# A change to a kernel

A Trainium2 kernel in Tile. Each change is traced through the code before it is run; then its result is given, and at the end why.

## The inputs

From the reference program:

~~~python
kernel_name = 'mk_seq_preln_d1_jaxref_r4_7d0c1f'
~~~

The reference program's inputs, by name, type and shape:

~~~text
L0_attn_dense: float32 [4, 1024, 256]
L0_attn_adj_rows: int32 [32768]
L0_attn_adj_cols: int32 [32768]
L0_attn_adj_vals: float32 [32768]
L0_attn_wq: float32 [256, 64]
L0_attn_wk: float32 [256, 64]
L0_attn_wv_w: float32 [256, 256]
L0_attn_wv_b: float32 [256]
L0_attn_qkv_w: float32 [256, 1536]
L0_attn_out_w: float32 [512, 256]
L0_attn_out_b: float32 [256]
L0_attn_conv_w: float32 [8, 1, 33, 1]
L0_ffn_Wr: float32 [8, 256]
L0_ffn_W1: float32 [8, 1024, 256]
L0_ffn_W2: float32 [8, 256, 1024]
L0_ffn_W3: float32 [8, 1024, 256]
~~~

## The kernel

This version passes the check below. Parts that the changes do not touch are left out, as marked.

~~~python
from contextlib import ExitStack
import concourse.bass as bass
import concourse.tile as tile
from concourse import bass_isa, mybir
from concourse.masks import make_identity
from concourse._compat import with_exitstack
F32 = mybir.dt.float32
BF16 = mybir.dt.bfloat16
I32 = mybir.dt.int32
AF = mybir.ActivationFunctionType
ALU = mybir.AluOpType
AX = mybir.AxisListType
PSUM = bass.MemoryType.PSUM
DRAM = bass.MemoryType.DRAM
P = 128
B, N, D = 4, 1024, 256
NT = N // P
KD = D // P
H, DH, M = 8, 64, 64
NP = H // 2
GL = P // (N // M)
CK = 33
CW = P + CK - 1
E = 32768
EC = E // P
CC = 88
EG = 8
DQ = 64
PL = 2
REST = 4
KB = 22
NX, FF = 8, 1024
NF = FF // P
NR = NX - 1
REG = B * N
NS = B * N // P + NR
SP = 64
ROWS = NR * REG + 8 * P
PINV = 6
EPS = 1e-5
@with_exitstack
def tile_kernel(
    ctx: ExitStack,
    tc: tile.TileContext,
    dense: bass.AP,
    adj_rows: bass.AP,
    adj_cols: bass.AP,
    adj_vals: bass.AP,
    wq: bass.AP,
    wk: bass.AP,
    wv_w: bass.AP,
    wv_b: bass.AP,
    qkv_w: bass.AP,
    out_w: bass.AP,
    out_b: bass.AP,
    conv_rev: bass.AP,
    wr_t: bass.AP,
    w1_t: bass.AP,
    w2_t: bass.AP,
    w3_t: bass.AP,
    out: bass.AP,
):
    nc = tc.nc
    mm = nc.tensor.matmul
    def pool(name, bufs=1, **kw):
        return tc.tile_pool(name=name, bufs=bufs, **kw)
    const = ctx.enter_context(pool("const"))
    main = ctx.enter_context(pool("main", 8))
    dram = ctx.enter_context(pool("dram", space=DRAM))
    dense_v = dense.rearrange("b (t p) d -> p t b d", p=P)
    out_v = out.rearrange("b (t p) d -> p t b d", p=P)
    x = []
    for t in range(NT):
        xt = main.tile([P, B, D], F32, tag="x", name=f"x{t}")
        nc.sync.dma_start(out=xt, in_=dense_v[:, t])
        x.append(xt)
    ident = const.tile([P, P], F32, name="ident")
    make_identity(nc, ident)
    eps = const.tile([P, 1], F32, name="eps")
    nc.gpsimd.memset(eps, EPS)
    ones = const.tile([P, P], F32, name="ones")
    nc.gpsimd.memset(ones, 1.0)
    iota_i = const.tile([P, P], I32, name="iota_i")
    nc.gpsimd.iota(iota_i, pattern=[[1, P]], base=0, channel_multiplier=0)
    iota = const.tile([P, P], F32, name="iota")
    nc.vector.tensor_copy(iota, iota_i)
    desc = const.tile([P, NX - 1], F32, name="desc")
    nc.vector.tensor_scalar(desc, iota[:, : NX - 1], -1.0, float(NX - 1), ALU.mult, ALU.add)
    identb = const.tile([P, P], BF16, name="identb")
    nc.vector.tensor_copy(identb, ident)
    def norm_stats(xt, t, what):
        mv = main.tile([P, B, 2], F32, tag="mv", name=f"mv{what}{t}", bufs=2)
        for b in range(B):
            st = main.tile([P, 6], F32, tag="st", name=f"st{what}{t}_{b}", bufs=4)
            nc.vector.bn_stats(st, xt[:, b, :])
            nc.vector.bn_aggr(mv[:, b, :], st)
        rstd = main.tile([P, B], F32, tag="rstd" + what, name=f"rstd{what}{t}")
        nmr = main.tile([P, B], F32, tag="nmr" + what, name=f"nmr{what}{t}")
        std = main.tile([P, B], F32, tag="std", name=f"std{what}{t}", bufs=2)
        nc.scalar.activation(std, mv[:, :, 1], AF.Sqrt, bias=eps)
        nc.vector.reciprocal(rstd, std)
        nc.vector.scalar_tensor_tensor(nmr, mv[:, :, 0], -1.0, rstd, ALU.mult, ALU.mult)
        return rstd, nmr
    def evac(i, dst, src, scale=None):
        if i % 2:
            if scale is None:
                nc.scalar.copy(dst, src)
            else:
                nc.scalar.activation(dst, src, AF.Copy, scale=scale)
        elif scale is None:
            nc.vector.tensor_copy(dst, src)
        else:
            nc.vector.tensor_scalar_mul(dst, src, scale)
    stats, scattered = [], []
    xg = const.tile([P, NT, D], F32, name="xg")
    a_d = [dram.tile([N * N, 1], F32, name=f"a_d{i}") for i in range(PL)]
    k_d = dram.tile([N, DQ], F32, name="k_d")
    conv_d = dram.tile([H, P * (CW + 1)], F32, name="conv_d")
    edges_end = ctx.enter_context(ExitStack())
    ed = edges_end.enter_context(pool("edges"))
    row_lo = ed.tile([P, EC], BF16, name="row_lo")
    row_hi = ed.tile([P, EC], BF16, name="row_hi")
    last3 = ed.tile([P, 3, EC], BF16, name="last3")
    lastv = ed.tile([P, NT], F32, name="lastv")
    good = ed.tile([P, NT], F32, name="good")
    qn = ed.tile([P, NT, DQ], F32, name="qn")
    kn = ed.tile([P, NT, DQ], F32, name="kn")
    keys = [ed.tile([P, EC], F32, name=f"key{i}") for i in range(3)]
    packed = [ed.tile([P, CC], F32, name=f"packed{i}") for i in range(3)]
    cell = ed.tile([P, CC], I32, name="cell")
    pval = ed.tile([P, CC], F32, name="pval")
    most = ed.tile([P, 1], F32, name="most")
    over = ed.tile([P, 1], I32, name="over")
    one_lo = ed.tile([P, CC // 4, 32, 4], BF16, name="one_lo")
    one_hi = ed.tile([P, 32, CC], BF16, name="one_hi")
    def split3(dst, src, tmp):
        for i in range(3):
            nc.vector.tensor_copy(dst(i), src)
            if i < 2:
                nc.vector.tensor_tensor(tmp, src, dst(i), ALU.subtract)
                src = tmp
    def edge_keys(et, rows_i, cols_i, vals):
        def wide(name, dt=F32):
            return et.tile([P, EC], dt, name=name, bufs=1)
        place, rf, rin = wide("place", I32), wide("rf"), wide("rin")
        nc.vector.tensor_scalar(place, rows_i, P - 1, None, ALU.bitwise_and)
        nc.vector.tensor_copy(row_lo, place)
# ... lines 148 to 160 left out
        n = et.tile([P, 1], F32, name="n")
# ... lines 162 to 166 left out
        nc.vector.tensor_scalar(mask, rin, -1.0, None, ALU.mult)
        what = rows_i
        nc.vector.scalar_tensor_tensor(what, cf, float(N), rf, ALU.mult, ALU.add)
        for i, key in enumerate(keys):
            if i:
                bits = vals.bitcast(I32)
                if i == 1:
                    nc.vector.tensor_scalar(
                        what, bits, 16, 0xFFFF, ALU.arith_shift_right, ALU.bitwise_and
                    )
                else:
                    nc.vector.tensor_scalar(what, bits, 0xFFFF, None, ALU.bitwise_and)
            nc.vector.tensor_tensor(what, what, place, ALU.bitwise_or)
            nc.vector.tensor_tensor(key.bitcast(I32), what, mask, ALU.bitwise_and)
        nc.vector.tensor_tensor(neg, neg, vals, ALU.mult)
        split3(lambda i: last3[:, i], neg, neg)
    def pick(keys, to):
        for key, s in zip(keys, to):
            nc.vector.max(s, key)
            nc.vector.match_replace(key, s, key, 0.0)
    def value(val, picked, b):
        _, b1, b2 = (s.bitcast(I32) for s in picked)
        nc.vector.tensor_scalar(b, b1, 0xFFFF, 16, ALU.bitwise_and, ALU.logical_shift_left)
        nc.vector.tensor_scalar(val.bitcast(I32), b2, 0xFFFF, None, ALU.bitwise_and)
        nc.vector.tensor_tensor(val.bitcast(I32), val.bitcast(I32), b, ALU.bitwise_or)
    def edge_pack(et, cs):
        w = cs.stop - cs.start
        b, none = et.tile([P, w], I32, name="pb"), et.tile([P, w], F32, name="none")
        first = packed[0][:, cs]
        nc.vector.tensor_scalar(none, first, 0.0, float(N * N), ALU.is_equal, ALU.mult)
        nc.vector.tensor_scalar(b, first.bitcast(I32), N * N - 1, None, ALU.bitwise_and)
        nc.vector.tensor_tensor(cell[:, cs], b, none, ALU.add)
        value(pval[:, cs], [s[:, cs] for s in packed], b)
        for i in range(cs.start, cs.stop):
# ... lines 201 to 206 left out
            if i and i % REST == 0:
                tc.add_manual_dep(
# ... lines 209 to 213 left out
    def edge_hots(et):
        lo, hi = et.tile([P, CC], BF16, name="lo5"), et.tile([P, CC], BF16, name="hi5")
        b = et.tile([P, CC], I32, name="hb")
        none = et.tile([P, CC], F32, name="hnone")
# ... lines 218 to 234 left out
    def edge_last(et, ps, gs):
        for g in gs:
            cs = slice(g * 16, g * 16 + 16)
            oh = et.tile([P, P, 16], BF16, tag="ohl", name=f"ohl{g}")
# ... lines 239 to 241 left out
            hi = et.tile([P, NT, 16], BF16, tag="hil", name=f"hil{g}")
# ... lines 243 to 246 left out
            rt = et.tile([P, 3, NT, 16], BF16, tag="rtl", name=f"rtl{g}")
# ... lines 248 to 252 left out
            pb = ps.tile([P, 512], F32, tag="ps", name=f"pl3_{g}")
# ... lines 254 to 257 left out
            if g:
                add = et.tile([P, NT], F32, tag="ladd", name=f"ladd{g}", bufs=2)
# ... lines 260 to 263 left out
    iota_x = ed.tile([P, P, 16], BF16, name="iota_x")
    nc.vector.tensor_copy(iota_x, iota.unsqueeze(2).to_broadcast([P, P, 16]))
    with ExitStack() as at:
# ... lines 267 to 273 left out
        rows_i = ap.tile([P, EC], I32, name="rows_i", bufs=1)
        cols_i = ap.tile([P, EC], I32, name="cols_i", bufs=1)
        vals = ap.tile([P, EC], F32, name="vals", bufs=1)
        for dst, src in ((rows_i, adj_rows), (cols_i, adj_cols), (vals, adj_vals)):
            nc.scalar.dma_start(out=dst, in_=src.rearrange("(p c) -> p c", c=EC))
        edge_keys(ap, rows_i, cols_i, vals)
        wqkv = hw.tile([P, KD, 3 * H * DH], F32, name="wqkv")
        nc.scalar.dma_start(out=wqkv, in_=qkv_w.rearrange("(k p) f -> p k f", p=P))
        wo = wp.tile([P, NP, D], F32, name="wo")
        nc.scalar.dma_start(out=wo, in_=out_w.rearrange("(c p) d -> p c d", p=P))
        wv_sb = const.tile([P, KD, D], F32, name="wv_sb")
        nc.scalar.dma_start(out=wv_sb, in_=wv_w.rearrange("(k p) d -> p k d", p=P))
        wvb = const.tile([P, D], F32, name="wvb")
        nc.scalar.dma_start(out=wvb, in_=wv_b.partition_broadcast(P))
        outb = const.tile([P, D], F32, name="outb")
        nc.scalar.dma_start(out=outb, in_=out_b.partition_broadcast(P))
        wr_sb = const.tile([P, KD, NX], F32, name="wr_sb")
        nc.scalar.dma_start(out=wr_sb, in_=wr_t.rearrange("(k p) e -> p k e", p=P))
        zero = ap.tile([P, N // 2], F32, name="zero", bufs=1)
# ... lines 293 to 308 left out
        band = wp.tile([P, H, CW], F32, name="band")
# ... lines 310 to 312 left out
        jbd = wp.tile([P, P], F32, name="jbd")
# ... lines 314 to 317 left out
        for c in (7, 15, 13):
            idc[c] = wp.tile([P, P], F32, name=f"id{c}")
            nc.gpsimd.tensor_scalar(idc[c], ident, float(c), None, ALU.mult)
        qbd = hw.tile([P, NP, B, P], F32, name="qbd")
        kbd = hw.tile([P, NP, P], F32, name="kbd")
        xbd = wp.tile([P, NP, P], F32, name="xbd")
        bbd = wp.tile([P, NP, P], F32, name="bbd")
        for z in (qbd, kbd, xbd, bbd):
            nc.gpsimd.memset(z, 0.0)
        d0T = hw.tile([P, KD, N], F32, name="d0T")
        klt = ap.tile([P, NP, B, M], F32, name="klt", bufs=1)
        pT = ap.tile([P, KD, B, M], F32, name="pT", bufs=1)
        rounds = [range(t * CC // 8 // NT, (t + 1) * CC // 8 // NT) for t in range(NT)]
        halves = {5: slice(0, 48), CC // 8 - 1: slice(48, CC)}
        for t in range(NT):
# ... lines 333 to 338 left out
            dt = ap.tile([P, B, D], F32, tag="dt", name=f"dt{t}")
# ... lines 340 to 344 left out
            tt = ap.tile([P, KD, B, P], F32, tag="tt", name=f"dT{t}")
            for k in range(KD):
                pt = ps.tile([P, B, P], F32, tag="ps", name=f"ptr{t}_{k}")
# ... lines 348 to 356 left out
        L = N // M
        for c in range(NP):
            pl = ps.tile([P, 2, B * M], F32, tag="ps", name=f"pl{c}")
# ... lines 360 to 371 left out
        a2 = ap.tile([P, B * NP, M], F32, name="a2", bufs=1)
        rsum = wp.tile([P, B * NP], F32, name="rsum")
        for h2 in range(2):
            pa2 = ps.tile([P, 8, M], F32, tag="ps", name=f"pa2_{h2}")
# ... lines 376 to 378 left out
            mx = ap.tile([P, 8], F32, tag="mx", name=f"mx2_{h2}")
# ... lines 380 to 383 left out
            sm = ap.tile([P, 8], F32, tag="sm", name=f"sm2_{h2}")
# ... lines 385 to 388 left out
        pcs = psw.tile([P, 2, 512], F32, tag="wide", name="pcs")
# ... lines 390 to 393 left out
        rc = wp.tile([P, 2], F32, name="rc")
        nc.vector.tensor_reduce(rc[:, 0:1], rsum, AX.X, ALU.max)
        nc.vector.tensor_reduce(rc[:, 1:2], pcs, AX.XY, ALU.max)
        rcm = wp.tile([P, 2], F32, name="rcm")
        nc.gpsimd.partition_all_reduce(rcm, rc, P, bass_isa.ReduceOp.max)
        isc = wp.tile([P, 1], F32, name="isc")
# ... lines 400 to 407 left out
        def zt(tag, name):
            return (ap if tag == "zT" else hp).tile([P, NP, P], F32, tag=tag, name=name)
        xT = wp.tile([P, NP, P], F32, name="xT")
        pxt = psz.tile([P, NP, P], F32, tag="pz", name="pxt")
# ... lines 412 to 417 left out
        def prod(name, lhsT, rhs):
            pz = psz.tile([P, NP, P], F32, tag="pz", name=name)
            for c in range(NP):
                mm(pz[:, c, :], lhsT=lhsT[:, c, :], rhs=rhs[:, c, :], start=True, stop=True)
            return pz
        def less(dst, c, pz):
            nc.vector.scalar_tensor_tensor(
                dst, pz, -1.0, idc[c].unsqueeze(1).to_broadcast([P, NP, P]), ALU.mult, ALU.add
            )
# ... lines 427 to 441 left out
        v = wp.tile([P, NT, H * DH], F32, name="v")
        for s in range(NT):
            pv = ps.tile([P, 512], F32, tag="ps", name=f"pv{s}")
# ... lines 445 to 450 left out
        for c in range(NP):
            qT = hp.tile([P, N], F32, tag="qT", name=f"qT{c}")
            kT = hp.tile([P, N], F32, tag="kT", name=f"kT{c}", bufs=1)
            for i, dst in ((0, qT), (1, kT)):
                f0 = i * H * DH + c * P
                for n2 in range(2):
                    pq = ps.tile([P, 512], F32, tag="ps", name=f"pq{c}_{i}_{n2}")
# ... lines 458 to 462 left out
            p3 = psw.tile([P, N], F32, tag="wide", name=f"p3_{c}")
# ... lines 464 to 466 left out
            mx3 = hp.tile([P, 1], F32, tag="mx3", name=f"mx3_{c}")
            nc.vector.tensor_reduce(mx3, p3, AX.X, ALU.max, negate=True)
            e3 = hp.tile([P, N], F32, tag="e3", name=f"e3_{c}", bufs=1)
            s3 = hp.tile([P, 1], F32, tag="s3", name=f"s3_{c}")
            nc.scalar.activation(e3, p3, AF.Exp, bias=mx3, accum_out=s3)
            nc.vector.reciprocal(s3, s3)
            e3T = hp.tile([P, NT, P], F32, tag="e3T", name=f"e3T{c}", bufs=1)
            for n2 in range(2):
                pt = ps.tile([P, 4, P], F32, tag="ps", name=f"pt3_{c}_{n2}")
# ... lines 476 to 479 left out
            pb = ps.tile([P, P], F32, tag="ps", name=f"pb{c}")
# ... lines 481 to 486 left out
            at1 = ap.tile([P, N], F32, tag="a1T", name=f"a1T{c}", bufs=NP)
            a1T.append(at1)
            for n2 in range(2):
                p1 = ps.tile([P, 8, M], F32, tag="ps", name=f"p1_{c}_{n2}")
# ... lines 491 to 494 left out
                mx = hp.tile([P, 8], F32, tag="mx", name=f"mx1_{c}_{n2}")
                nc.vector.tensor_reduce(mx, p1, AX.X, ALU.max)
                a1 = hp.tile([P, 8, M], F32, tag="a1", name=f"a1_{c}_{n2}")
                nc.vector.tensor_tensor(a1, p1, mx.unsqueeze(2).to_broadcast([P, 8, M]), ALU.subtract)
                nc.scalar.activation(a1, a1, AF.Exp)
                sm = hp.tile([P, 8], F32, tag="sm", name=f"sm1_{c}_{n2}")
# ... lines 501 to 503 left out
                pt = ps.tile([P, 4, P], F32, tag="ps", name=f"pt1_{c}_{n2}")
# ... lines 505 to 517 left out
        for c in range(NP):
            ot = a1T[c]
            oT.append(ot)
            for n2 in range(2):
                lo, hi = n2 * 512, n2 * 512 + 512
                po = ps.tile([P, 512], F32, tag="ps", name=f"po{c}_{n2}")
                mm(po, lhsT=zb[:, c, :], rhs=a1T[c][:, lo:hi], start=True, stop=False)
                for j in range(2):
                    h = 2 * c + j
                    reach = []
                    for s in range(NT):
                        o0 = s * P - CK // 2
                        a, b = max(o0, lo), min(o0 + CW, hi)
                        if a < b:
                            reach.append((s, a, b, a - o0))
                    for n, (s, a, b, j0) in enumerate(reach):
                        mm(po[64 * j : 64 * j + 64, a - lo : b - lo],
                           lhsT=v[:, s, h * DH : (h + 1) * DH], rhs=band[:, h, j0 : j0 + b - a],
                           start=False, stop=(n == len(reach) - 1))
                evac(n2, ot[:, lo:hi], po)
        for t in range(NT):
            px = ps.tile([P, D], F32, tag="ps", name=f"px{t}")
# ... lines 540 to 543 left out
        wqk = ep.tile([P, KD, P], F32, name="wqk", bufs=1)
        nc.sync.dma_start(out=wqk[:, :, 0:64], in_=wq.rearrange("(k p) d -> p k d", p=P))
        nc.sync.dma_start(out=wqk[:, :, 64:128], in_=wk.rearrange("(k p) d -> p k d", p=P))
        e0T = ep.tile([P, KD, N], F32, name="e0T", bufs=1)
        for t in range(NT):
            rstd, nmr = stats[t]
            e0 = ep.tile([P, D], F32, tag="e0", name=f"e0_{t}", bufs=3)
            nc.vector.tensor_scalar(e0, x[t][:, 0, :], rstd[:, 0:1], nmr[:, 0:1], ALU.mult, ALU.add)
            nc.vector.tensor_tensor(e0, e0, xg[:, t, :], ALU.add)
            pt = ps.tile([P, 512], F32, tag="ps", name=f"pte{t}")[:, 0 : KD * P].rearrange(
# ... lines 554 to 558 left out
        for n2 in range(2):
            ts = slice(n2 * 4, n2 * 4 + 4)
            pq = ps.tile([P, 4, 2 * DQ], F32, tag="ps", name=f"pqk{n2}")
            for i in range(4):
# ... lines 563 to 566 left out
            nc.vector.tensor_scalar_mul(qn[:, ts], pq[:, :, 0:DQ], 0.125)
        nc.sync.dma_start(out=k_d.rearrange("(t p) d -> p t d", p=P), in_=kn)
        pce = ps.tile([P, 512], F32, tag="ps", name="pce")
        for i in range(CC):
            mm(pce[0:32, 0:32], lhsT=one_lo[:, i // 4, :, i % 4], rhs=one_hi[:, :, i],
               start=(i == 0), stop=(i == CC - 1))
        spread = ep.tile([32, 4, P], F32, name="spread", bufs=1)
# ... lines 574 to 578 left out
        edges = wp.tile([32, NT, 4], F32, name="edges")
        nc.vector.tensor_copy(edges.rearrange("p t h -> p (t h)"), pce[0:32, 0:32])
        pn = ps.tile([P, 512], F32, tag="ps", name="pn")
        for h in range(4):
            mm(pn[:, 0:NT], lhsT=spread[:, h, :], rhs=edges[:, :, h], start=(h == 0), stop=False)
        onesb = wp.tile([P, 1], BF16, name="onesb")
        nc.vector.memset(onesb, 1.0)
        av = []
        for c in range(NT):
            av.append(late.tile([P, N], F32, tag="T", name=f"av{c}"))
            for i in range(PL):
                ac = ep.tile([P, N], F32, tag="ac", name=f"ac{c}_{i}") if i else av[c]
                nc.sync.dma_start(out=ac, in_=a_v[i][:, c])
                nz = ep.tile([P, NT, P], BF16, tag="nz", name=f"nz{c}_{i}")
                nc.vector.tensor_scalar(
# ... lines 594 to 600 left out
            for t in range(NT):
                mm(pn[:, t : t + 1], lhsT=nz[:, t, :], rhs=onesb,
                   start=False, stop=(c == NT - 1 and t == NT - 1))
        nc.vector.tensor_scalar(good, pn[:, 0:NT], -0.5, None, ALU.is_gt)
        bad = wp.tile([P, NT], BF16, name="bad")
        nc.vector.tensor_scalar(bad, pn[:, 0:NT], -0.5, None, ALU.is_lt)
        fan = ep.tile([P, 4, 32, 4], BF16, name="fan", bufs=1)
# ... lines 608 to 610 left out
        ptab = ps.tile([P, 512], F32, tag="ps", name="ptab")[:, 0:32].rearrange(
# ... lines 612 to 616 left out
        lane_i = wp.tile([P, 1], I32, name="lane_i")
        nc.gpsimd.iota(lane_i, pattern=[[1, 1]], base=0, channel_multiplier=1)
        nc.vector.tensor_scalar(lane_i, lane_i, 3, None, ALU.bitwise_and)
        lane = wp.tile([P, 1], F32, name="lane")
        nc.vector.tensor_copy(lane, lane_i)
        col4 = wp.tile([P, 4], F32, name="col4")
        nc.vector.tensor_scalar(col4, iota[:, 0:4], lane, None, ALU.is_equal)
        table = ep.tile([P, 4, 32], BF16, name="table", bufs=1)
# ... lines 625 to 628 left out
        lo_t = ep.tile([P, CC // 4, P], BF16, name="lo_t", bufs=1)
        for g in range(0, CC // 4, 8):
            n = min(8, CC // 4 - g)
            pt = ps.tile([P, 8, P], BF16, tag="ps", name=f"plo{g}")
# ... lines 633 to 637 left out
        hit = ep.tile([P, CC], F32, name="hit", bufs=1)
        for g in range(0, CC, 16):
            n = min(16, CC - g)
            pk = ps.tile([P, 16, 32], F32, tag="ps", name=f"pk{g}")
# ... lines 642 to 645 left out
            hx = ep.tile([P, 16, 32], F32, tag="hx", name=f"hx{g}")
# ... lines 647 to 651 left out
        nbad = wp.tile([P, 1], F32, name="nbad")
        nc.vector.tensor_reduce(nbad, hit, AX.X, ALU.add)
        worst = wp.tile([P, 1], F32, name="worst")
# ... lines 655 to 657 left out
        taken = ep.tile([P, CC], I32, name="taken", bufs=1)
        nc.vector.tensor_scalar(taken, hit, -1.0, None, ALU.mult)
        for s3 in packed:
            b = s3.bitcast(I32)
            nc.vector.tensor_tensor(b, b, taken, ALU.bitwise_and)
    rc_ = ctx.enter_context(pool("r", side="right"))
    wpool = ctx.enter_context(pool("w", 2, side="right"))
    ph = ctx.enter_context(pool("ph", 4, space=PSUM))
    po_ = ctx.enter_context(pool("po", 2, space=PSUM))
    pm = ctx.enter_context(pool("pm", 2, space=PSUM))
    latest = [None]
    def load_expert(e, name):
        return load_up(e, name) + (load_down(e, name),)
    def load_up(e, name):
        w1 = wpool.tile([P, KD, FF], F32, tag="w1", name=f"w1_{name}")
        w3 = wpool.tile([P, KD, FF], F32, tag="w3", name=f"w3_{name}")
        for dst, src in ((w1, w1_t), (w3, w3_t)):
            latest[0] = nc.sync.dma_start(
                out=dst, in_=src[e, :, :].rearrange("o (k p) f -> p (o k) f", p=P)
            ).ins
        return w1, w3
    def load_down(e, name):
        w2 = wpool.tile([P, NF, D], F32, tag="w2", name=f"w2_{name}")
        latest[0] = nc.sync.dma_start(
            out=w2, in_=w2_t[e, :, :].rearrange("o (f p) d -> p (o f) d", p=P)
        ).ins
        return w2
    meta_d = dram.tile([ROWS, 4], F32, name="meta_d")
    y_d = dram.tile([B * N, D], F32, name="y_d")
    r_d = dram.tile([B * N, D], F32, name="r_d")
    low = rc_.tile([P, P], F32, name="low")
# ... lines 689 to 693 left out
    tok = rc_.tile([P, NT * B], F32, name="tok")
    own = rc_.tile([P, 1], F32, name="own")
    start = rc_.tile([P, NR], F32, name="start")
    nc.vector.tensor_scalar(start, iota[:, 0:NR], float(REG), None, ALU.mult)
    alpha = const.tile([P, NT], F32, name="alpha")
    nalpha = const.tile([P, NT], F32, name="nalpha")
    val = [None] * NT
    def turned(pl, xt, name):
        tt = pl.tile([P, KD, B, P], F32, tag="tt", name=f"tv{name}", bufs=1)
        for k in range(KD):
            pt = pm.tile([P, B, P], F32, tag="pm", name=f"ptv{name}_{k}")
            for b in range(B):
                nc.tensor.transpose(pt[:, b, :], xt[:, b, k * P : (k + 1) * P], ident)
            evac(k, tt[:, k], pt)
        return tt
    def values(t, tt, ps, tag):
        vt = late.tile([P, B, D], F32, tag="T", name=f"val{t}")
        val[t] = vt
        for b2 in range(2):
            bs = slice(2 * b2, 2 * b2 + 2)
            pv = ps.tile([P, 2, D], F32, tag=tag, name=f"pval{t}_{b2}")
            for i in range(2):
# ... lines 716 to 721 left out
    with ExitStack() as tl:
        sp = tl.enter_context(pool("s", 2))
        tok_i = sp.tile([P, NT * B], I32, name="tok_i", bufs=1)
        nc.gpsimd.iota(tok_i, pattern=[[P, NT], [N, B]], base=0, channel_multiplier=1)
        nc.vector.tensor_copy(tok, tok_i)
        own_i = sp.tile([P, 1], I32, name="own_i", bufs=1)
        nc.gpsimd.iota(own_i, pattern=[[1, 1]], base=0, channel_multiplier=1)
        nc.vector.tensor_copy(own, own_i)
        free = sp.tile([P, ROWS // P // 8, 4], F32, name="free", bufs=1)
        nc.gpsimd.memset(free, 0.0)
        nc.gpsimd.memset(free[:, :, 1:2], float(1 << 20))
        for rows in meta_d.rearrange("(q p c) w -> q p c w", q=8, p=P):
            nc.gpsimd.dma_start(out=rows, in_=free)
        w_all = load_expert(slice(0, 1), "a")
        def dot(dst, g):
            m = sp.tile([P, NT, DQ], F32, tag="m", name="m")
            nc.vector.tensor_tensor(m, g, qn, ALU.mult)
            nc.vector.tensor_reduce(dst, m, AX.X, ALU.add)
        def direct(keys, name, acc, first, last):
            def some(what, dt=F32):
                return sp.tile([P, EG], dt, tag="d" + what, name=f"d{what}{name}")
            picked = [some(f"p{i}") for i in range(3)]
            pick(keys, picked)
            b0 = picked[0].bitcast(I32)
            b, col, dv, lo, hi = some("b", I32), some("c", I32), some("v"), some("l"), some("h")
            nc.vector.tensor_scalar(col, b0, 10, N - 1, ALU.logical_shift_right, ALU.bitwise_and)
            kg = sp.tile([P, EG, DQ], F32, tag="kg", name=f"kg{name}")
            for i in range(EG):
                nc.gpsimd.indirect_dma_start(
                    out=kg[:, i, :], out_offset=None, in_=k_d,
                    in_offset=bass.IndirectOffsetOnAxis(ap=col[:, i : i + 1], axis=0),
                )
            value(dv, picked, b)
            nc.vector.tensor_scalar(b, b0, P - 1, None, ALU.bitwise_and)
            nc.vector.tensor_copy(lo, b)
            nc.vector.tensor_scalar(b, b0, 7, NT - 1, ALU.logical_shift_right, ALU.bitwise_and)
            nc.vector.tensor_copy(hi, b)
            oh = sp.tile([P, EG, P], F32, tag="oh", name=f"oh{name}")
            shape = [P, EG, P]
            nc.vector.tensor_tensor(
                oh, lo.unsqueeze(2).to_broadcast(shape), iota.unsqueeze(1).to_broadcast(shape),
                ALU.is_equal,
            )
            hv = sp.tile([P, EG, NT], F32, tag="hv", name=f"hv{name}")
            shape = [P, EG, NT]
            nc.vector.tensor_tensor(
                hv, hi.unsqueeze(2).to_broadcast(shape),
                iota[:, 0:NT].unsqueeze(1).to_broadcast(shape), ALU.is_equal,
            )
            nc.vector.tensor_tensor(hv, hv, dv.unsqueeze(2).to_broadcast(shape), ALU.mult)
            for i in range(EG):
                kv = sp.tile([P, NT, DQ], F32, tag="kv", name=f"kv{name}_{i}")
# ... lines 774 to 778 left out
                mm(acc, lhsT=oh[:, i, :], rhs=kv,
                   start=(first and i == 0), stop=(last and i == EG - 1))
        ar = sp.tile([P, NT], F32, name="ar", bufs=1)
        term = sp.tile([P, NT], F32, name="term", bufs=1)
        lastk = sp.tile([P, P], F32, name="lastk", bufs=1)
        nc.vector.tensor_copy(lastk, ident[:, P - 1 : P].to_broadcast([P, P]))
        pg = ph.tile([P, NT, DQ], F32, tag="ph", name="pg")
        for c in range(NT):
            for t in range(NT):
                mm(pg[:, t, :], lhsT=av[c][:, t * P : (t + 1) * P], rhs=kn[:, c, :],
                   start=(c == 0 and t == 0), stop=(c == NT - 1 and t == NT - 1))
        pk = pm.tile([P, 512], F32, tag="pm", name="pkl")
        mm(pk[:, 0:DQ], lhsT=lastk, rhs=kn[:, NT - 1, :], start=True, stop=True)
# ... lines 792 to 796 left out
        pg = ph.tile([P, NT, DQ], F32, tag="ph", name="pg_bad")
# ... lines 798 to 800 left out
        for t in range(2):
            rstd, nmr = stats[t]
            ln = sp.tile([P, B, D], F32, tag="ln", name=f"ln{t}", bufs=1)
# ... lines 804 to 808 left out
            values(t, turned(sp, ln, f"e{t}"), ph, "ph")
        beyond = nc.values_load(over[0:1, 0:1], min_val=0, max_val=EC)
        with tc.If(beyond > 0):
            pg = ph.tile([P, NT, DQ], F32, tag="ph", name="pg_more")
            more = [packed] * (CC // EG - 1) + [keys] * ((EC - CC) // EG)
            for i, ks in enumerate(more):
                direct(ks, f"m{i}", pg, i == 0, i == len(more) - 1)
            dot(term, pg)
            nc.vector.tensor_tensor(ar, ar, term, ALU.add)
        am = sp.tile([P, 1], F32, name="am", bufs=1)
        nc.vector.tensor_reduce(am, ar, AX.X, ALU.max)
        amx = sp.tile([P, 1], F32, name="amx", bufs=1)
        nc.gpsimd.partition_all_reduce(amx, am, P, bass_isa.ReduceOp.max)
        nc.vector.tensor_scalar_mul(amx, amx, -1.0)
        asum = sp.tile([P, 1], F32, name="asum", bufs=1)
        nc.scalar.activation(alpha, ar, AF.Exp, bias=amx, accum_out=asum)
        pt = pm.tile([P, 512], F32, tag="pm", name="ptot")
        mm(pt[:, 0:1], lhsT=ones, rhs=asum, start=True, stop=True)
        rtot = sp.tile([P, 1], F32, name="rtot", bufs=1)
# ... lines 828 to 830 left out
    edges_end.close()
    hpool = ctx.enter_context(pool("h"))
    tp = ctx.enter_context(pool("t"))
    yT, gates = [None] * NT, [None] * NT
    run = [start]
    def place(t, sel, gate):
        seen = tp.tile([P, B + 1, NR], F32, tag="seen", name=f"seen{t}", bufs=2)
        pt = pm.tile([P, 512], F32, tag="pm", name=f"ppl{t}")
        w = B * NR
        sv = sel.rearrange("p b e -> p (b e)")
        mm(pt[:, 0:w], lhsT=low, rhs=sv, start=True, stop=True)
        mm(pt[:, w : 2 * w], lhsT=ones, rhs=sv, start=True, stop=True)
        before = pt[:, 0:w].rearrange("p (b e) -> p b e", b=B)
# ... lines 844 to 847 left out
        nxt = main.tile([P, NR], F32, tag="run", name=f"run{t}", bufs=2)
        nc.vector.tensor_copy(nxt, seen[:, B, :])
        run.append(nxt)
        at = tp.tile([P, B, NR], F32, tag="at", name=f"at{t}", bufs=2)
        nc.vector.tensor_tensor(at, before, seen[:, 0:B, :], ALU.add)
        nc.vector.tensor_tensor(at, at, sel, ALU.mult)
        pf = tp.tile([P, B], F32, tag="pf", name=f"pf{t}", bufs=2)
        nc.vector.tensor_reduce(pf, at, AX.X, ALU.add)
        pos = tp.tile([P, B], I32, tag="pos", name=f"pos{t}", bufs=2)
        nc.vector.tensor_copy(pos, pf)
        info = tp.tile([P, B, 4], F32, tag="info", name=f"info{t}", bufs=2)
        tv = tok[:, t * B : t * B + B].unsqueeze(2)
        nc.vector.tensor_copy(info[:, :, 0:1], tv)
        nc.vector.tensor_copy(info[:, :, 1:2], tv)
        nc.vector.tensor_copy(info[:, :, 2:3], gate)
        nc.vector.tensor_copy(info[:, :, 3:4], tv)
        for b in range(B):
            nc.gpsimd.indirect_dma_start(
                out=meta_d, out_offset=bass.IndirectOffsetOnAxis(ap=pos[:, b : b + 1], axis=0),
                in_=info[:, b, :], in_offset=None,
            )
    def prologue(t):
        rstd, nmr = stats[t]
        xt = x[t]
        enc = tp.tile([P, B, D], F32, tag="enc", name=f"enc{t}", bufs=2)
        sig = tp.tile([P, B, D], F32, tag="sig", name=f"sig{t}", bufs=2)
        u = tp.tile([P, B, D], F32, tag="u", name=f"u{t}", bufs=2)
        for b in range(B):
            nc.scalar.activation(
                enc[:, b, :], xt[:, b, :], AF.Identity, bias=nmr[:, b : b + 1], scale=rstd[:, b : b + 1]
            )
        if val[t] is None:
            values(t, turned(tp, enc, t), pm, "pm")
        nc.vector.tensor_tensor(
            enc, enc, xg[:, t, :].unsqueeze(1).to_broadcast([P, B, D]), ALU.add
        )
        for b2 in range(2):
            bs = slice(2 * b2, 2 * b2 + 2)
            nc.scalar.activation(sig[:, bs, :], val[t][:, bs, :], AF.Sigmoid, scale=nalpha[:, t : t + 1])
            nc.vector.scalar_tensor_tensor(
# ... lines 888 to 894 left out
        y = tp.tile([P, B, D], F32, tag="enc", name=f"y{t}", bufs=2)
        for b in range(B):
            nc.scalar.activation(
                y[:, b, :], xt[:, b, :], AF.Identity, bias=nmr2[:, b : b + 1], scale=rstd2[:, b : b + 1]
            )
        nc.sync.dma_start(out=y_d.rearrange("(b t p) d -> p t b d", b=B, p=P)[:, t], in_=y)
        yt = late.tile([P, KD, B, P], F32, tag="T", name=f"yT{t}")
        yT[t] = yt
        for k in range(KD):
            pt = pm.tile([P, B, P], F32, tag="pm", name=f"pty{t}_{k}")
# ... lines 905 to 907 left out
        plg = pm.tile([P, 512], F32, tag="pm", name=f"plg{t}")[:, 0 : B * NX].rearrange(
# ... lines 909 to 914 left out
        def small(name, w):
            return tp.tile([P, B, w], F32, tag=name, name=f"{name}{t}")
        def bc(a, w):
            return a.to_broadcast([P, B, w])
        mx, sm = small("gmx", 1), small("gsm", 1)
        p, eq, best = small("gp", NX), small("geq", NX - 1), small("gbest", 1)
# ... lines 921 to 936 left out
        g = main.tile([P, B, 1], F32, tag="gates", name=f"gates{t}")
# ... lines 938 to 940 left out
    def slots():
        def row(name, w=NR, dt=F32):
            return rc_.tile([P, w], dt, name=name)
        n, ni, ns, si, so = row("n"), row("ni", NR, I32), row("ns"), row("si"), row("so")
        nc.vector.tensor_tensor(n, run[-1], start, ALU.subtract)
        nc.vector.tensor_scalar(ni, n, float(P - 1), None, ALU.add)
        nc.vector.tensor_scalar(ni, ni, 7, None, ALU.arith_shift_right)
        nc.vector.tensor_copy(ns, ni)
        nc.vector.tensor_tensor_scan(si, ones[:, 0:NR], ns, 0.0, ALU.mult, ALU.add)
        nc.vector.tensor_tensor(so, si, ns, ALU.subtract)
        ge, ef, off, bf = row("ge"), row("ef", 1), row("off"), row("bf", 1)
        bi = row("bi", 1, I32)
        nc.vector.tensor_scalar(ge, so, own, None, ALU.is_le)
        nc.vector.tensor_reduce(ef, ge, AX.X, ALU.add)
        nc.vector.tensor_scalar(ef, ef, -1.0, None, ALU.add)
        nc.vector.tensor_scalar(ge, iota[:, 0:NR], ef, None, ALU.is_equal)
        nc.vector.scalar_tensor_tensor(off, start, 1.0 / P, so, ALU.mult, ALU.subtract)
        nc.vector.tensor_tensor(ge, ge, off, ALU.mult)
        nc.vector.tensor_reduce(bf, ge, AX.X, ALU.add)
        nc.vector.tensor_tensor(bf, bf, own, ALU.add)
        nc.vector.tensor_scalar(bf, bf, float(ROWS // P - 1), None, ALU.min)
        nc.vector.tensor_copy(bi, bf)
        mg = rc_.tile([SP, P, 4], F32, name="mg")
        nc.gpsimd.indirect_dma_start(
            out=mg.rearrange("s p w -> s (p w)"), out_offset=None,
            in_=meta_d.rearrange("(c p) w -> c (p w)", p=P),
            in_offset=bass.IndirectOffsetOnAxis(ap=bi[0:SP, :], axis=0),
        )
        gs = rc_.tile([P, NS, NR], F32, name="gs")
        shape = [P, NS, NR]
        nc.vector.tensor_tensor(
            gs, iota[:, 0:NS].unsqueeze(2).to_broadcast(shape),
            so.unsqueeze(1).to_broadcast(shape), ALU.is_ge,
        )
        es = row("es", NS)
        nc.vector.tensor_reduce(es, gs, AX.X, ALU.add)
        tab = row("tab", NS, I32)
        nc.vector.tensor_copy(tab, es)
        pt = pm.tile([P, 512], F32, tag="pm", name="pmg")
        for w in range(3):
            nc.tensor.transpose(pt[:, w * SP : (w + 1) * SP], mg[:, :, w], ident[0:SP, 0:SP])
        ids = rc_.tile([P, 2, SP], I32, name="ids")
        nc.vector.tensor_copy(ids.rearrange("p w s -> p (w s)"), pt[:, 0 : 2 * SP])
        gate = row("gate", SP)
        nc.scalar.copy(gate, pt[:, 2 * SP : 3 * SP])
        return tab, ids, gate
    def up(t, hs, fs):
        w1, w3, _ = w_all
        rhs = yT[t].rearrange("p k b n -> p k (b n)")
        for f in fs:
            pa = ph.tile([P, 512], F32, tag="ph", name=f"pa{t}_{f}")
            pb = ph.tile([P, 512], F32, tag="ph", name=f"pb{t}_{f}")
            for dst, w in ((pa, w1), (pb, w3)):
                for k in range(KD):
                    mm(dst, lhsT=w[:, k, f * P : (f + 1) * P], rhs=rhs[:, k, :],
                       start=(k == 0), stop=(k == KD - 1))
            sa = tp.tile([P, 512], F32, tag="sa", name=f"sa{t}_{f}", bufs=3)
            nc.scalar.activation(sa, pa, AF.Silu)
            ht = hpool.tile([P, 512], F32, tag="h", name=f"h{t}_{f}", bufs=12)
            nc.vector.tensor_tensor(ht, sa, pb, ALU.mult)
            hs.append(ht)
    def down(t, hs, w2):
        for b in range(B):
            po = po_.tile([P, D], F32, tag="po", name=f"po{t}_{b}")
            for f in range(NF):
                mm(po, lhsT=hs[f][:, b * P : (b + 1) * P], rhs=w2[:, f, :],
                   start=(f == 0), stop=(f == NF - 1))
            nc.vector.scalar_tensor_tensor(
                x[t][:, b, :], po, gates[t][:, b, :], x[t][:, b, :], ALU.mult, ALU.add
            )
    def finish(t):
        rt = tp.tile([P, B, D], F32, tag="u", name=f"r{t}", bufs=2)
        nc.sync.dma_start(out=rt, in_=r_d.rearrange("(b t p) d -> p t b d", b=B, p=P)[:, t])
        nc.vector.tensor_tensor(x[t], x[t], rt, ALU.add)
        nc.sync.dma_start(out=out_v[:, t], in_=x[t])
    def slot_expert(s):
        with tc.issue_after(latest[0]):
            return bass.ds(nc.sync.value_load(tab[0:1, s : s + 1], min_val=1, max_val=NR), 1)
    def slot_rows(s):
        ys = tp.tile([P, D], F32, tag="ys", name=f"ys{s}", bufs=4)
        nc.gpsimd.indirect_dma_start(
            out=ys, out_offset=None, in_=y_d,
            in_offset=bass.IndirectOffsetOnAxis(ap=ids[:, 0, s : s + 1], axis=0),
        )
        return ys
    def slot_in(s, ys):
        pt = pm.tile([P, KD, P], F32, tag="pm", name=f"pys{s}")
        for k in range(KD):
            nc.tensor.transpose(pt[:, k, :], ys[:, k * P : (k + 1) * P], ident)
        yst = tp.tile([P, KD, P], F32, tag="yst", name=f"yst{s}", bufs=2)
        evac(s, yst, pt)
        return yst
    def slot_up(s, w, yst, half):
        w1, w3 = w
        fs = slice(half * 512, half * 512 + 512)
        pa = ph.tile([P, 512], F32, tag="ph", name=f"sa{s}_{half}")
        pb = ph.tile([P, 512], F32, tag="ph", name=f"sb{s}_{half}")
        for dst, wt in ((pa, w1), (pb, w3)):
            for k in range(KD):
                mm(dst, lhsT=yst[:, k, :], rhs=wt[:, k, fs], start=(k == 0), stop=(k == KD - 1))
        sa = tp.tile([P, 512], F32, tag="sa", name=f"ssa{s}_{half}", bufs=3)
        nc.scalar.activation(sa, pa, AF.Silu)
        h = hpool.tile([P, 512], F32, tag="h", name=f"sh{s}_{half}", bufs=12)
        nc.vector.tensor_tensor(h, sa, pb, ALU.mult)
        return h
    def slot_turn(s, h, half):
        pt = pm.tile([P, 512], F32, tag="pm", name=f"pht{s}_{half}")
        for i in range(4):
            nc.tensor.transpose(pt[:, i * P : (i + 1) * P], h[:, i * P : (i + 1) * P], ident)
        ht = hpool.tile([P, 512], F32, tag="h", name=f"sht{s}_{half}", bufs=12)
        evac(half, ht, pt)
        return ht
    def slot_down(s, w2, hts):
        po = po_.tile([P, D], F32, tag="po", name=f"spo{s}")
        for f in range(NF):
            i = f % 4
            mm(po, lhsT=hts[f // 4][:, i * P : (i + 1) * P], rhs=w2[:, f, :],
               start=(f == 0), stop=(f == NF - 1))
        ot = tp.tile([P, D], F32, tag="ot", name=f"ot{s}", bufs=2)
        nc.vector.tensor_scalar(ot, po, gate[:, s : s + 1], None, ALU.mult)
        nc.gpsimd.indirect_dma_start(
            out=r_d, out_offset=bass.IndirectOffsetOnAxis(ap=ids[:, 1, s : s + 1], axis=0),
            in_=ot, in_offset=None, bounds_check=B * N - 1, oob_is_err=False,
        )
    prologue(0)
    done = 0
    last = None
    for t in range(NT // 2):
        hs = []
        up(t, hs, range(0, 2))
        if last is not None:
            down(*last)
        for _ in range(3):
            if done + 1 < NT:
                done += 1
                prologue(done)
        up(t, hs, range(2, NF))
        last = (t, hs, w_all[2])
    tab, ids, gate = slots()
    rows = {s: slot_rows(s) for s in range(3)}
    who = slot_expert(0)
    w13 = {0: load_up(who, "s0")}
    w2s = {0: load_down(who, "s0")}
    down(*last)
    yst = slot_in(0, rows.pop(0))
    prev = None
    for s in range(NS):
        if s + 3 < NS:
            rows[s + 3] = slot_rows(s + 3)
        if s + 1 < NS:
            nxt = slot_expert(s + 1)
            w13[s + 1] = load_up(nxt, f"s{s + 1}")
        if s:
            w2s[s] = load_down(who, f"s{s}")
        h0 = slot_up(s, w13[s], yst, 0)
        if prev is not None:
            prev[1].append(slot_turn(prev[0], prev[2], 1))
        h1 = slot_up(s, w13.pop(s), yst, 1)
        t0 = slot_turn(s, h0, 0)
        if s + 1 < NS:
            yst = slot_in(s + 1, rows.pop(s + 1))
            who = nxt
        if prev is not None:
            slot_down(prev[0], w2s.pop(prev[0]), prev[1])
        prev = (s, [t0], h1)
    w_all = load_expert(slice(0, 1), "b")
    last = None
    for t in range(NT // 2, NT):
        hs = []
        up(t, hs, range(0, 2))
        if last is None:
            prev[1].append(slot_turn(prev[0], prev[2], 1))
            slot_down(prev[0], w2s.pop(prev[0]), prev[1])
            for i in range(NT // 2):
                finish(i)
        else:
            down(*last)
            finish(last[0])
        up(t, hs, range(2, NF))
        last = (t, hs, w_all[2])
    down(*last)
    finish(last[0])
def kernel(**inputs):
    import numpy as np
    import concourse.bacc as bacc
    from concourse.bass_utils import run_bass_kernel_spmd
    a = {k: np.asarray(v) for k, v in inputs.items()}
    at, ff = "L0_attn_", "L0_ffn_"
    given = {
        "dense": a[at + "dense"],
        "adj_rows": a[at + "adj_rows"],
        "adj_cols": a[at + "adj_cols"],
        "adj_vals": a[at + "adj_vals"],
        "wq": a[at + "wq"],
        "wk": a[at + "wk"],
        "wv_w": a[at + "wv_w"],
        "wv_b": a[at + "wv_b"],
        "qkv_w": a[at + "qkv_w"],
        "out_w": a[at + "out_w"],
        "out_b": a[at + "out_b"],
        "conv_rev": a[at + "conv_w"][:, 0, ::-1, 0],
        "wr_t": a[ff + "Wr"].T,
        "w1_t": a[ff + "W1"].transpose(0, 2, 1),
        "w2_t": a[ff + "W2"].transpose(0, 2, 1),
        "w3_t": a[ff + "W3"].transpose(0, 2, 1),
    }
    nc = bacc.Bacc("TRN2", target_bir_lowering=False, num_devices=1)
    arrays, args = {}, []
    for name, v in given.items():
        v = np.ascontiguousarray(v)
        arrays[f"in_{name}"] = v
        args.append(nc.dram_tensor(f"in_{name}", v.shape, mybir.dt.from_np(v.dtype), kind="ExternalInput").ap())
    args.append(nc.dram_tensor("out_0", (B, N, D), F32, kind="ExternalOutput").ap())
    with tile.TileContext(nc) as tc:
        tile_kernel(tc, *args)
    r = run_bass_kernel_spmd(nc, [arrays], core_ids=[0])
    return r.results[0]["out_0"]
~~~

## The check

Each version is built for the chip and then run in the instruction-level simulator with its race detector on. The run must end, and the outputs must be finite and agree with the reference within bounds. A version can fail by a data race, a semaphore race, a deadlock, NaN or inf, wrong values, a read of memory that it has not written, or a refusal by the build. The simulator fills memory that was never written with NaN and refuses most reads of bytes that still belong to an earlier tile. Tile gives a tile its slot at its first write; tiles of one tag take their slots in the order in which the code first writes them, while other ready work may be reordered; a deadlock over slots is found when the kernel is built.

## Change 1, to the kernel above

~~~diff
--- before.py
+++ after.py
@@ -1,4 +1,4 @@
-from contextlib import ExitStack
+from contextlib import ExitStack, nullcontext
 import concourse.bass as bass
 import concourse.tile as tile
 from concourse import bass_isa, mybir
@@ -35,6 +35,7 @@
 REG = B * N
 NS = B * N // P + NR
 SP = 64
+TAIL = (34, 36)
 ROWS = NR * REG + 8 * P
 PINV = 6
 EPS = 1e-5
@@ -684,7 +685,7 @@
         return w2
     meta_d = dram.tile([ROWS, 4], F32, name="meta_d")
     y_d = dram.tile([B * N, D], F32, name="y_d")
-    r_d = dram.tile([B * N, D], F32, name="r_d")
+    e_d = dram.tile([B * N, D], F32, name="e_d")
     low = rc_.tile([P, P], F32, name="low")
     nc.gpsimd.memset(low, 1.0)
     nc.gpsimd.affine_select(
@@ -974,6 +975,8 @@
         )
         es = row("es", NS)
         nc.vector.tensor_reduce(es, gs, AX.X, ALU.add)
+        full = row("full", 1, I32)
+        nc.vector.tensor_copy(full, si[:, NR - 1 : NR])
         tab = row("tab", NS, I32)
         nc.vector.tensor_copy(tab, es)
         pt = pm.tile([P, 512], F32, tag="pm", name="pmg")
@@ -983,7 +986,7 @@
         nc.vector.tensor_copy(ids.rearrange("p w s -> p (w s)"), pt[:, 0 : 2 * SP])
         gate = row("gate", SP)
         nc.scalar.copy(gate, pt[:, 2 * SP : 3 * SP])
-        return tab, ids, gate
+        return tab, ids, gate, full
     def up(t, hs, fs):
         w1, w3, _ = w_all
         rhs = yT[t].rearrange("p k b n -> p k (b n)")
@@ -1008,18 +1011,15 @@
             nc.vector.scalar_tensor_tensor(
                 x[t][:, b, :], po, gates[t][:, b, :], x[t][:, b, :], ALU.mult, ALU.add
             )
-    def finish(t):
-        rt = tp.tile([P, B, D], F32, tag="u", name=f"r{t}", bufs=2)
-        nc.sync.dma_start(out=rt, in_=r_d.rearrange("(b t p) d -> p t b d", b=B, p=P)[:, t])
-        nc.vector.tensor_tensor(x[t], x[t], rt, ALU.add)
-        nc.sync.dma_start(out=out_v[:, t], in_=x[t])
+    def keep(t):
+        nc.sync.dma_start(out=e_d.rearrange("(b t p) d -> p t b d", b=B, p=P)[:, t], in_=x[t])
     def slot_expert(s):
-        with tc.issue_after(latest[0]):
+        with tc.issue_after(latest[0]) if latest[0] is not None else nullcontext():
             return bass.ds(nc.sync.value_load(tab[0:1, s : s + 1], min_val=1, max_val=NR), 1)
-    def slot_rows(s):
-        ys = tp.tile([P, D], F32, tag="ys", name=f"ys{s}", bufs=4)
+    def slot_rows(s, what, src):
+        ys = tp.tile([P, D], F32, tag=what, name=f"{what}{s}", bufs=4)
         nc.gpsimd.indirect_dma_start(
-            out=ys, out_offset=None, in_=y_d,
+            out=ys, out_offset=None, in_=src,
             in_offset=bass.IndirectOffsetOnAxis(ap=ids[:, 0, s : s + 1], axis=0),
         )
         return ys
@@ -1057,69 +1057,68 @@
             mm(po, lhsT=hts[f // 4][:, i * P : (i + 1) * P], rhs=w2[:, f, :],
                start=(f == 0), stop=(f == NF - 1))
         ot = tp.tile([P, D], F32, tag="ot", name=f"ot{s}", bufs=2)
-        nc.vector.tensor_scalar(ot, po, gate[:, s : s + 1], None, ALU.mult)
+        nc.vector.scalar_tensor_tensor(
+            ot, po, gate[:, s : s + 1], sofar.pop(s), ALU.mult, ALU.add
+        )
         nc.gpsimd.indirect_dma_start(
-            out=r_d, out_offset=bass.IndirectOffsetOnAxis(ap=ids[:, 1, s : s + 1], axis=0),
+            out=out_rows, out_offset=bass.IndirectOffsetOnAxis(ap=ids[:, 1, s : s + 1], axis=0),
             in_=ot, in_offset=None, bounds_check=B * N - 1, oob_is_err=False,
         )
     prologue(0)
-    done = 0
     last = None
-    for t in range(NT // 2):
+    for t in range(NT):
         hs = []
         up(t, hs, range(0, 2))
         if last is not None:
             down(*last)
-        for _ in range(3):
-            if done + 1 < NT:
-                done += 1
-                prologue(done)
-        up(t, hs, range(2, NF))
-        last = (t, hs, w_all[2])
-    tab, ids, gate = slots()
-    rows = {s: slot_rows(s) for s in range(3)}
-    who = slot_expert(0)
-    w13 = {0: load_up(who, "s0")}
-    w2s = {0: load_down(who, "s0")}
-    down(*last)
-    yst = slot_in(0, rows.pop(0))
-    prev = None
-    for s in range(NS):
-        if s + 3 < NS:
-            rows[s + 3] = slot_rows(s + 3)
-        if s + 1 < NS:
-            nxt = slot_expert(s + 1)
-            w13[s + 1] = load_up(nxt, f"s{s + 1}")
-        if s:
-            w2s[s] = load_down(who, f"s{s}")
-        h0 = slot_up(s, w13[s], yst, 0)
-        if prev is not None:
-            prev[1].append(slot_turn(prev[0], prev[2], 1))
-        h1 = slot_up(s, w13.pop(s), yst, 1)
-        t0 = slot_turn(s, h0, 0)
-        if s + 1 < NS:
-            yst = slot_in(s + 1, rows.pop(s + 1))
-            who = nxt
-        if prev is not None:
-            slot_down(prev[0], w2s.pop(prev[0]), prev[1])
-        prev = (s, [t0], h1)
-    w_all = load_expert(slice(0, 1), "b")
-    last = None
-    for t in range(NT // 2, NT):
-        hs = []
-        up(t, hs, range(0, 2))
-        if last is None:
-            prev[1].append(slot_turn(prev[0], prev[2], 1))
-            slot_down(prev[0], w2s.pop(prev[0]), prev[1])
-            for i in range(NT // 2):
-                finish(i)
+            keep(last[0])
+        if t + 1 < NT:
+            prologue(t + 1)
         else:
-            down(*last)
-            finish(last[0])
+            tab, ids, gate, full = slots()
+            rows = {s: slot_rows(s, "ys", y_d) for s in range(3)}
+            who = slot_expert(0)
+            w13 = {0: load_up(who, "s0")}
+            w2s = {0: load_down(who, "s0")}
         up(t, hs, range(2, NF))
         last = (t, hs, w_all[2])
     down(*last)
-    finish(last[0])
+    keep(last[0])
+    out_rows = out.rearrange("b n d -> (b n) d")
+    sofar = {}
+    def run_slots(ss, yst, who):
+        prev = None
+        for s in ss:
+            if s + 3 < NS:
+                rows[s + 3] = slot_rows(s + 3, "ys", y_d)
+            sofar[s] = slot_rows(s, "xs", e_d)
+            if s + 1 < NS:
+                nxt = slot_expert(s + 1)
+                w13[s + 1] = load_up(nxt, f"s{s + 1}")
+            if s not in w2s:
+                w2s[s] = load_down(who, f"s{s}")
+            h0 = slot_up(s, w13[s], yst, 0)
+            if prev is not None:
+                prev[1].append(slot_turn(prev[0], prev[2], 1))
+            h1 = slot_up(s, w13.pop(s), yst, 1)
+            t0 = slot_turn(s, h0, 0)
+            if s + 1 < NS:
+                yst = slot_in(s + 1, rows.pop(s + 1))
+                who = nxt
+            if prev is not None:
+                slot_down(prev[0], w2s.pop(prev[0]), prev[1])
+            prev = (s, [t0], h1)
+        prev[1].append(slot_turn(prev[0], prev[2], 1))
+        slot_down(prev[0], w2s.pop(prev[0]), prev[1])
+        return yst, who
+    used = nc.values_load(full[0:1, 0:1], min_val=B * N // P, max_val=NS)
+    yst = slot_in(0, rows.pop(0))
+    with ExitStack() as tail:
+        for lo, hi in zip((0,) + TAIL, TAIL + (NS,)):
+            if lo:
+                tail.enter_context(tc.If(used > lo))
+                latest[0] = None
+            yst, who = run_slots(range(lo, hi), yst, who)
 def kernel(**inputs):
     import numpy as np
     import concourse.bacc as bacc
~~~

### Trace

1. Hunks in order.
- Import of `nullcontext`; `TAIL = (34, 36)`.
- DRAM tile `r_d` becomes `e_d`, [4096, 256] F32.
- `slots` gains `full`, [128, 1] I32 in `rc_`, copied from `si[:, 6:7]`.
- `finish` becomes `keep`: DMA of `x[t]` to `e_d`; the direct store to `out_v` goes.
- `slot_expert` tolerates `latest[0] is None`.
- `slot_rows` takes tag and source; new tag "xs", 4 slots of [128, 256] F32 in `tp`.
- `slot_down` computes `po * gate + sofar`, and scatters into `out_rows`.
- The driver runs all 8 dense tiles first, one `prologue` per trip, then slots 0..33, 34..35 under `If(used > 34)`, and 36..38 under a nested `If(used > 36)`. NS = 32 + 7 = 39.

2. New operands. `scalar_tensor_tensor(ot, po, gate[:, s:s+1], sofar)` has one PSUM tensor, one SBUF tensor and an SBUF pointer scalar, all from partition 0. The Trainium skill, "PSUM — Partial Sum Buffer", allows VectorE one tensor input from PSUM and does not count pointer scalars. The `full` copy is F32 to I32 on VectorE in SBUF. Both are legal.

3. Space. "xs" adds 4 x 1 KiB per partition to `tp`, `full` a padded few bytes. Tag "u" survives through `prologue`. The total cannot be formed from the printed lines; the growth is about 4 KiB, a small open risk.

4. Names. `out_rows` and `sofar` are bound before `run_slots` first calls `slot_down`. `tab, ids, gate, full` are bound at t = 7, after `prologue(7)` ran at t = 6, so `run[-1]` holds the final counts provided `prologue` calls `place`; that call is in lines left out.

5. Who writes `e_d` before "xs" reads it? `keep(0..6)` run at t = 1..7 after `down`, and `keep(7)` follows the last `down`. All 8 x 128 x 4 = 4096 rows are written before `sofar[0] = slot_rows(0, "xs", e_d)` in code order, on a tracked DRAM tile. Empty slot rows carry id 0 from `memset(free, 0.0)`, a written row; their scatter id 1 << 20 exceeds `bounds_check=4095` and is dropped. No NaN comes in.

6. Is every output row written once? `pos` gives each token one `meta_d` row when `sel` is one-hot; `sel` is formed in lines left out. The earlier `finish` read all of `r_d`, which only the scatter wrote, and unwritten rows would have been NaN, so the scatter reaches all 4096 tokens. The value is e_d row + po * gate, the same sum `finish` formed. The scatters to `out_rows` all name the whole tensor with distinct rows, and Tile tracks write after write.

7. Which slots matter? `si[:, 6]` is the sum of `ns` = ceil(n/128) over 7 experts: at least 32, at most 38, inside `min_val=32, max_val=39`. Slots 0..used-1 hold tokens. used = 33 needs no If; 35 takes the first If (34, 35); 37 takes both. For s >= used, `bf` points into the last region past its filled blocks, rows with id 1 << 20. Coverage holds.

8. Tag "T" in `late` holds av0..7, val and yT; its `bufs` is left out. Earlier, `prologue(7)` ran at t = 2 while yT2..yT7 were live, and yT4..7 lived through the slot loop. Now at trip t only yT[t], val[t+1], yT[t+1] are live. Pressure falls.

9. Weight tags, `wpool` with 2 slots. At t = 7: w1_a is read by `up(7, 2..8)`, w1_s0 takes slot two. w1_s1 needs w1_a released; its readers precede it in code. w2_a is last read by the final `down`, w2_s0 has slot two, w2_s1 is loaded at s = 1. In trip s, w1_{s+1} waits on w1_{s-1}, whose readers are in trip s-1. w2_s waits on w2_{s-2}, read by `slot_down(s-2)` in trip s-1. Every wait points backward in code.

10. Tags "ys", "xs", "h" in the straight part. ys0..2 at t = 7, ys3 at s = 0 (4 slots), ys4 at s = 1 waits on `slot_in(0)`, already traced. xs_s is read by `slot_down(s)` in trip s+1, so two or three are live of 4. "h": at t = 7 the 8 tiles of t = 6 plus 2 make 10 of 12 before `down(6)`.

11. First boundary, s = 33. The guards test `NS`, not `hi`, so trip 33 prefetches. Written outside, first read inside: ys35 (s = 32), ys36 (s = 33), w1/w3_s34, yst34. ys33 and ys34 were read by `slot_in` at s = 32, 33. The tail of `run_slots` consumes h1, w2_33 and xs33. At entry: "ys" 2 of 4 live, "w1" and "w3" 1 of 2, "yst" 1 of 2, "w2" and "xs" none.

12. Does the If body need a slot only outside code can free? Trip 34: ys37 (third slot), w1_s35 (free slot, w1_33 read outside earlier), w2_34, yst35 (second slot). Trip 35: ys38 needs a slot: ys35 was read at trip 34 and 36, 37, 38 make three live even otherwise with ys35 four, so it fits. w1_s36 needs a slot while w1_s35 is live: the only candidate is w1_s34, written outside and last read inside. Likewise w3_s36, and yst36 against yst34. If a tile written outside is released after its last reader inside the block, this closes. If its release falls after the whole block, w1_s36 has no slot and the build finds a deadlock. The printed lines do not say which.

13. Inner If, trips 36..38. At entry w1_s36, yst36, ys37, ys38 are live from the enclosing block. Trip 36 writes w1_s37 into the slot of w1_s35. Trip 37 writes w1_s38, which needs w1_s36's slot, and yst38, which needs yst36's. The same question as step 12 arises; nothing follows the nested blocks, so a skipped block leaves no later reader or waiter.

14. Registers. `who` = `ds` for slot 34 is loaded on SyncE at trip 33 and used in the block by `load_down(who, "s34")` on SyncE; it is set on every path into the block. `latest[0] = None` at entry avoids an edge to an outside instruction, and `load_up` sets it again inside. `values_load` of `full` follows its VectorE write as a tracked read. Skipped blocks leave prefetch DMAs unread, which the kernel's closing drain covers.

15. Weighing. By the printed lines the sums, the coverage of `out` and the written-before-read chains hold, and every slot wait points at an earlier reader in code. The riskiest new access is the "xs" gather from `e_d`, closed by `keep(last[0])` after the final `down(*last)`. The open risk is slot release across the `If` edges for "w1", "w3" and "yst", which would show as a build-time deadlock; no printed line makes it certain, since w1_s34's last reader `slot_up(34, ..., 1)` precedes the load of w1_s36. A space refusal ranks below it. The forecast is a pass, with deadlock as the likeliest alternative.

Verdict before the run: it passes the check (chance of passing: 57 in 100).

### Result

The version deadlocked.

~~~text
DeadlockException: Deadlock detected!
Tile w1_s37_10301 (needed by I-10287, BassTileConditionalBlock from kernel.py::1116) is waiting for a slot of tag 'w1' of pool 'w' (bufs=2); all of that tag's slots are held by w1_s34_10054, w1_s36_10207.
If the tiles on a line above must be live at the same time, raise bufs= for their tag or give some of them another tag.
  line 1153, in kernel: with tile.TileContext(nc) as tc:
~~~

## Trying a fix

The inner conditional block cannot place `w1_s37`: the two "w1" slots are held by `w1_s34` and `w1_s36`. Step 12 left the release open, and step 13 wrongly gave `w1_s37` the slot of `w1_s35`. `w1_s34` is loaded in trip 33, outside `If(used > 34)`, and read inside it, so it stays held until that block ends. `w1_s36`, loaded in trip 35, takes the slot of `w1_s35` and is held across the nested block. The cause is the prefetch guards `s + 1 < NS`, which cross both edges. "w3" and "yst" (34 and 36, 2 slots each) slip the same way; "ys" crosses through `s + 3 < NS`. A repair must write and read these tiles within one block. More slots would cost space; ending prefetch at each range's stop does not.

~~~diff
--- before.py
+++ after.py
@@ -1090,8 +1090,8 @@
         prev = None
         for s in ss:
-            if s + 3 < NS:
+            if s + 3 < ss.stop:
                 rows[s + 3] = slot_rows(s + 3, "ys", y_d)
             sofar[s] = slot_rows(s, "xs", e_d)
-            if s + 1 < NS:
+            if s + 1 < ss.stop:
                 nxt = slot_expert(s + 1)
                 w13[s + 1] = load_up(nxt, f"s{s + 1}")
@@ -1103,5 +1103,5 @@
             h1 = slot_up(s, w13.pop(s), yst, 1)
             t0 = slot_turn(s, h0, 0)
-            if s + 1 < NS:
+            if s + 1 < ss.stop:
                 yst = slot_in(s + 1, rows.pop(s + 1))
                 who = nxt
@@ -1119,4 +1119,9 @@
                 tail.enter_context(tc.If(used > lo))
                 latest[0] = None
+                for s in range(lo, min(lo + 3, hi)):
+                    rows[s] = slot_rows(s, "ys", y_d)
+                who = slot_expert(lo)
+                w13[lo] = load_up(who, f"s{lo}")
+                yst = slot_in(lo, rows.pop(lo))
             yst, who = run_slots(range(lo, hi), yst, who)
 def kernel(**inputs):
~~~

No "w1", "w3", "yst" or "ys" tile now crosses an `If` edge. Slots 34 and 35 finish in the outer block before the inner one, whose `w1_s38` waits only for `w1_s36`, read in trip 36 of the same block. "ys" needs at most three of four slots there. No tile is added. What remains is a fault the deadlock hid, such as the ordering of loads and scatters around the blocks. A pass is likelier than not. Chance of passing: 74 in 100.

The patched version passed the check.

The run confirms that no tag stalls once prefetch ends at each range's stop; the patch cures the fault, though not run on a chip. It gives up prefetch across the edges 33/34 and 35/36. "A repair must write and read these tiles within one block" is too strong: a tile may cross an edge while a slot stays free. Closing the first `If` before the second would end the hold on `w1_s34` there. The "ys" hunk was not tested alone.

## Why change 1 failed

The deciding rule is shown by the message: a tile written outside a conditional block and read inside it keeps its slot until that block ends, wherever its last reader stands. `tail.enter_context(tc.If(used > lo))` leaves the outer block open around the inner one, so the tiles held at the two edges add up and fill both slots. The earlier kernel prefetched the same way, but no `If` surrounded its slot loop.

On a chip. The build stops while the instructions are being ordered, so no program exists and nothing reaches a chip.

The trace in hindsight. Steps 12 and 13 reached the place, and step 15 closed it wrongly: "no printed line makes it certain, since w1_s34's last reader `slot_up(34, ..., 1)` precedes the load of w1_s36". That assumed a release in the middle of a block.

Step 12's "the only candidate is w1_s34" is false: w1_s35 could free its slot through readers later in the code. Its "w1_s36 has no slot and the build finds a deadlock" is false for the same reason; the late release came true, but w1_s36 was placed. Its "Likewise w3_s36, and yst36 against yst34" falls with it: w3_s35 and yst35 could free theirs.

Step 9's "w1_{s+1} waits on w1_{s-1}" and "Every wait points backward in code", and step 15's "every slot wait points at an earlier reader in code", fail inside the blocks: w1_s36 waited on w1_s35, whose last readers follow its load, and w1_s37 on tiles held by open blocks.

Step 13's entry list omits w1_s34, w3_s34, yst34, ys35 and ys36, which the outer block still holds, and w3_s36. Its stall, put at w1_s38, comes one load earlier.

The space risk of step 3 did not arise: the patched version keeps "xs" and passed.

To carry over. At the entry of each `tc.If` block, count per tag every tile written outside and read inside or after it as held to the block's end, adding those held by enclosing blocks. If the body allocates from that tag, at least one slot of `bufs` must remain free.
